# A change to a kernel

A Trainium2 kernel in raw Bass. Each change is traced through the code before it is run; then its result is given, and at the end why.

## The inputs

From the reference program:

~~~python
kernel_name = 'mk_gnn_ffn_d1_gnn_r8_9b7e7c'
~~~

The reference program's inputs, by name, type and shape:

~~~text
x: float32 [1250, 768]
src: int32 [21250]
dst: int32 [21250]
L0_gnn_W1: float32 [1024, 768]
L0_gnn_att_src1: float32 [8, 128]
L0_gnn_att_dst1: float32 [8, 128]
L0_gnn_b1: float32 [1024]
L0_gnn_W2: float32 [768, 1024]
L0_gnn_att_src2: float32 [1, 768]
L0_gnn_att_dst2: float32 [1, 768]
L0_gnn_b2: float32 [768]
L0_ffn_fc1_w: float32 [384, 768]
L0_ffn_fc1_b: float32 [384]
L0_ffn_fc2_w: float32 [768, 384]
L0_ffn_fc2_b: float32 [768]
L0_ffn_gate_pair: float32 [6, 2, 768]
L0_ffn_atom_in_w: float32 [5, 384, 768]
L0_ffn_atom_in_b: float32 [5, 384]
L0_ffn_atom_out_w: float32 [5, 768, 384]
L0_ffn_atom_out_b: float32 [5, 768]
L0_ffn_balance_bias: float32 [6, 2]
~~~

## The kernel

This version passes the check below. Parts that the changes do not touch are left out, as marked.

~~~python
from contextlib import ExitStack
import concourse.bass as bass
from concourse import mybir
F32 = mybir.dt.float32
F32R = mybir.dt.float32r
F16 = mybir.dt.float16
I32 = mybir.dt.int32
ACT = mybir.ActivationFunctionType
ALU = mybir.AluOpType
RMAX = bass.bass_isa.ReduceOp.max
N, D = 1250, 768
H, C = 8, 128
HC = H * C
FH = 384
NE = 21250
NP = 125
NT = N // NP
NG = NT // 2
GW = 2 * NP
# ... lines 20 to 22 left out
SUB = 5
NW = NT * SUB
WD = N // NW
# ... lines 26 to 29 left out
KD, KC, KF = D // 128, HC // 128, FH // 128
HALF = D // 2
NCLS, NATOM = 6, 5
TOK = 32
QW = D // 4
UNIT0, PIECE = 256, 128
UNITS = [range(0, 8), range(8, NATOM * KF)]
SLOPE = 0.2
EPS = 1e-16
LN_EPS = 1e-5
# ... lines 40 to 45 stand in the diff
TBANK = [0, 1, 6, 7, 0]
TFREE = [0, -3, -2, -1, 1]
ATOM_SRC = [(0, 3), (0, 4), (1, 3), (1, 4), (2, 3), (2, 4)]
# ... lines 49 to 51 left out
    engine.nop(nofuse=True)
def freed(engine, semaphore, value):
    if not (isinstance(value, int) and value <= 0):
        engine.wait_ge(semaphore, value)
# ... lines 56 to 60 left out
def gnn_ffn_kernel(nc, x, src_cols, dst_cols, dst_rows, W1, W1T, as1T, ad1T, b1c, W2, W2T, as2T, ad2T,
                   b2, fc1T, fc1b, fc2T, fc2b, gate_pair, atom_inT, atom_inb, atom_outT, atom_outb,
                   balance, out):
    h1_d = nc.dram_tensor("h1_scratch", (N, HC), F32).ap()
    row_d = nc.dram_tensor("src_logit_rows", (H, 2, N), F32).ap()
    lc_d = nc.dram_tensor("log_count_scratch", (N, N), F32).ap()
    ctx = ExitStack()
    with ctx:
        def sb(name, shape, dt=F32, where=ctx):
            return where.enter_context(nc.sbuf_tensor(name, shape, dt))
        def sem(name):
            return ctx.enter_context(nc.semaphore(name))
        ident = sb("ident", [128, 128])
        zeros16 = sb("zeros16", [NP, 128], F16)
        att1 = sb("att1", [C, 2, H])
        att2 = sb("att2", [128, 2, KD])
        attz = sb("attz", [C, H, 2 * H])
        watt1 = sb("watt1", [128, KD, 2 * H])
        watt2 = sb("watt2", [128, KC, 2])
        nad1 = sb("nad1", [NP, H, NT])
        nad2 = sb("nad2", [NP, NT])
        b1_sb = sb("b1_sb", [C, H])
        fc1b_sb = sb("fc1b_sb", [128, KF])
# ... lines 84 to 89 stand in the diff
        w_ctx.close()
        w_ctx = ExitStack()
        w2n_sb = sb("w2n_sb", [128, KD, HC], F32, w_ctx)
        w_ctx.close()
        w_ctx = ExitStack()
        atom_w = [sb(f"atom_w{i}", [128, KD * FH], F32, w_ctx) for i in range(2)]
# ... lines 96 to 111 left out
        pad0 = sb("pad0", [NP, 6 * N], F32, early)
# ... lines 113 to 140 left out
        LC = sb("LC", [NP, NT, N])
        p1 = ExitStack()
        iota2 = sb("iota2", [CE, SUB * NP, 2], F16, p1)
        gcol = sb("gcol", [CE, COLS], F32, p1)
        r16 = sb("r16", [CE, COLS], F16, p1)
        g16 = [sb(f"g16_{p}", [CE, COLS], F16, p1) for p in range(2)]
        hotk = [sb(f"hotk{w}", [CE, TRIP, NP, 2], F16, p1) for w in range(SUB)]
        hotr = [sb(f"hotr{w}", [CE, TRIP, GW, 2], F16, p1) for w in range(SUB)]
        LCw = [sb(f"LCw{p}", [NP, SUB * GW], F32, p1) for p in range(2)]
        stats = [sb(f"stats{p}", [NP, 2, 6], F32, p1) for p in range(2)]
        mv = [sb(f"mv{p}", [NP, 2], F32, p1) for p in range(2)]
        var = [sb(f"var{p}", [NP, 1], F32, p1) for p in range(2)]
        rstd = [sb(f"rstd{p}", [NP, 1], F32, p1) for p in range(2)]
# ... lines 154 to 164 stand in the diff
        whole.close()
        xT_lo = [sb(f"xT_lo{p}", [128, KD, NP], F32R, p1) for p in range(2)]
        xT_lo_first = sb("xT_lo_first", [128, KD, NP], F32R, p1)
        h1st = [sb(f"h1st{p}", [NP, HC], F32, p1) for p in range(2)]
        rows1 = sb("rows1", [H, 2, N], F32, p1)
        tile_rows = [sb(f"tile_rows{p}", [2 * H, NP], F32, p1) for p in range(2)]
        p1.close()
        p3 = ExitStack()
        asb = [sb("asb0", [128, 2, N], F32, p3), None]
        L = [sb(f"L{r}", [NP, N], F32, p3) for r in range(4)]
        asb[1] = sb("asb1", [128, 2, N], F32, p3)
# ... lines 176 to 184 left out
        wrow2 = sb("wrow2", [2, HC], F32, p3)
        PT = [sb(f"PT{s}", [NP, NT, GW], F32, p3) for s in range(2)]
        hT = sb("hT", [C, H, N], F32, p3)
# ... lines 188 to 193 left out
        fc1_sb = sb("fc1_sb", [128, KD, FH], F32, p4)
# ... lines 195 to 203 left out
        L5 = [sb(f"L5_{j}", [NP, N], F32, p4) for j in range(2)]
        LCt = [sb(f"LCt{j}", [NP, N], F32, p4) for j in range(2)]
        asb2 = sb("asb2", [NP, 2, N], F32, p4)
# ... lines 207 to 218 left out
        tokT = sb("tokT", [128, KD, TOK], F32, p4)
# ... lines 220 to 233 left out
        yT = sb("yT", [128, KD, 2, NP], F32, p4)
        gT = sb("gT", [128, KF, GW], F32, p4)
        atom_w.append(sb("atom_w2", [128, KD * FH], F32, p4))
# ... lines 237 to 240 left out
        bank = [ctx.enter_context(nc.psum_tensor(f"bank{b}", [128, 512], F32)) for b in range(8)]
# ... lines 242 to 246 left out
        wattp, watt_done = sem("wattp"), sem("watt_done")
        x_in = [sem(f"x_in{p}") for p in range(2)]
        stat_step, rstd_ready, xn_ready, xt_full, xT_ready = (
            sem(n) for n in ("stat_step", "rstd_ready", "xn_ready", "xt_full", "xT_ready"))
        logit_full, logit_rows, column_full, logit_done, h1_full, h1_out = (
# ... lines 252 to 257 stand in the diff
        hot_ready = [sem(f"hot_ready{w}") for w in range(SUB)]
        hot_used = [sem(f"hot_used{w}") for w in range(SUB)]
# ... lines 260 to 263 left out
        as1c_out, row1_full, row1_out = sem("as1c_out"), sem("row1_full"), sem("row1_out")
# ... lines 265 to 293 left out
        w1_hi_done, w1_lo_done, xT_lo_done = sem("w1_hi_done"), sem("w1_lo_done"), sem("xT_lo_done")
# ... lines 295 to 297 left out
        def _(sp):
# ... lines 299 to 304 left out
            def store_lc(t):
                sp.wait_ge(lc_done, t + 1)
                flat = lc_d.rearrange("n m -> (n m)")[t * NP * N:(t + 1) * NP * N]
# ... lines 308 to 338 left out
            def load_logits(q, h):
                row = row_d[ds(h, 1), :, :].rearrange("a b n -> a (b n)")
                sp.dma_start(asb[q][:, :, :].rearrange("p b n -> p (b n)"), row.to_broadcast([128, 2 * N])
# ... lines 342 to 348 stand in the diff
            for p in range(2):
                sp.wait_ge(h1_stored[p], TWO * (NG - 1))
            sp.wait_ge(xn_ready, NT)
            for a, b in ROWS:
                sp.dma_start(h1s[0][a:b, 0:8, :], h1_d[0:FIRST, 0:C].rearrange("(s p) c -> p s c", p=NP)[a:b, :, :]
# ... lines 354 to 358 left out
            for a, b in ROWS:
                sp.dma_start(h1s[0][a:b, 8:NT, :], h1_d[FIRST:N, 0:C].rearrange("(s p) c -> p s c", p=NP)[a:b, :, :]
                             ).then_inc(head_in[0], 16)
            load_lc(9)
            sp.wait_ge(rows_stored, 32)
# ... lines 364 to 367 left out
            for k in range(KD):
# ... lines 369 to 397 left out
            def load_atom(s):
# ... lines 399 to 401 left out
                sp.dma_start(atom_w[s % 3][:, :].rearrange("p (k n) -> p k n", k=KD if s < NATOM else KF),
# ... lines 403 to 407 left out
            sp.dma_start(b2_sb[:, :], b2.to_broadcast([128, D])).then_inc(bias_in, 16)
            sp.dma_start(fc2b_sb[:, :], fc2b.to_broadcast([128, D])).then_inc(bias_in, 16)
# ... lines 410 to 415 left out
            for r, rows in enumerate(([r for _, r in ATOM_SRC], [l for l, _ in ATOM_SRC])):
                for n in range(0, NCLS):
                    sp.dma_start(bo[n:n + 1, r, :], atom_outb[rows[n]:rows[n] + 1, :]).then_inc(cls_in, 16)
# ... lines 419 to 438 left out
        def _(pool):
            pool.memset(ident[:, :], 0.0).then_inc(consts_made, 1)
            pool.wait_ge(consts_made, 1)
            pool.affine_select(out=ident[:, :], in_=ident[:, :], compare_op=ALU.not_equal, fill=1.0,
# ... lines 443 to 458 left out
            def scale_of(t):
# ... lines 460 to 463 left out
                freed(pool, xn_ready, t - 1)
                pool.tensor_tensor(rstd[p][:, :], var[p][:, :], powers[:, 0:1], ALU.pow).then_inc(rstd_ready, 1)
                pool.wait_ge(rstd_ready, t + 1)
                pool.tensor_scalar(nmr[p][:, :], mv[p][:, 0:1], rstd[p][:, 0:1], -1.0, ALU.mult, ALU.mult
                                   ).then_inc(nmr_ready, 1)
# ... lines 469 to 479 stand in the diff
                    pool.dma_start(x5[j][a:b, :], x[t * NP + a:t * NP + b, :]).then_inc(x5_in[j], 16)
            def add_biases(i):
# ... lines 482 to 506 left out
        def _(act):
            for a, b in ROWS:
# ... lines 509 to 515 stand in the diff
                p = t % 2
                act.wait_ge(nmr_ready, t + 1)
                freed(act, xt_full, t - 1)
                act.activation(xn[p][:, :], xin[p][:, :], ACT.Identity, bias=nmr[p][:, 0:1],
                               scale=rstd[p][:, 0:1]).then_inc(xn_ready, 1)
            def rows_turned(t):
                p = t % 2
                act.wait_ge(xt_full, t + 1)
                freed(act, h1_full, t - 1)
                act.copy(xT[p][:, 0:4, :], bank[3][:, 0:4 * NP].rearrange("p (k n) -> p k n", k=4))
                act.copy(xT[p][:, 4:6, :], bank[4][:, 0:2 * NP].rearrange("p (k n) -> p k n", k=2))
                act.copy(xT_hi[p][:, 0:4, :], bank[3][:, 0:4 * NP].rearrange("p (k n) -> p k n", k=4))
                act.copy(xT_hi[p][:, 4:6, :], bank[4][:, 0:2 * NP].rearrange("p (k n) -> p k n", k=2)
                         ).then_inc(xT_ready, 1)
            def log_counts(t):
                act.wait_ge(cnt_full, t + 1)
                freed(act, lc_stored[t % 2], TWO * (t // 2))
                for b in range(3):
                    c0, c1 = b * 2 * GW, min((b + 1) * 2 * GW, SUB * GW)
                    last = act.activation(LCw[t % 2][:, c0:c1], bank[b][0:NP, 0:c1 - c0], ACT.Ln,
                                          bias=tiny[:, 0:1], scale=2.0)
                last.then_inc(ln_done, 1)
# ... lines 538 to 545 stand in the diff
                for a, b in ROWS:
                    act.dma_start(h1_d[t * NP + a:t * NP + b, :], h1st[t % 2][a:b, :]).then_inc(h1_stored[t % 2], 16)
            act.wait_ge(consts_made, 4)
# ... lines 549 to 552 left out
                    act.dma_start(xin[t % 2][a:b, :], x[t * NP + a:t * NP + b, :]).then_inc(x_in[t % 2], 16)
            normalise(0)
            rows_turned(0)
# ... lines 556 to 569 stand in the diff
                    if i + 3 < NT:
                        load_x(i + 3)
                if i + 1 < NT:
                    log_counts(i + 1)
# ... lines 574 to 588 left out
            def evac(hh, k, first=False, last=False):
# ... lines 590 to 593 left out
                for b in range(5):
# ... lines 595 to 597 left out
                    act.copy(PT[(k - lag) % 2][:, 2 * b:2 * b + 2, :],
                             bank[TBANK[b]][0:NP, 0:2 * GW].rearrange("p (s n) -> p s n", s=2)
                             ).then_inc(tb_evac, 1)
            def rdb_copy(hh, k, first=False, last=False):
# ... lines 602 to 608 left out
                elif k == lag:
                    for p in range(2):
                        act.wait_ge(h1_stored[p], TWO * NG)
                    act.wait_ge(rows_stored, 32)
                i = (k - lag) % 2
                act.copy(rdb[i][:, :], bank[4 + i][:, 0:GW]).then_inc(rdb_ready, 1)
# ... lines 615 to 635 left out
                step(0, k, first=True)
            with act.Fori(1, H // 2) as hh:
                for k in range(2 * NG):
# ... lines 639 to 645 stand in the diff
                act.copy(w2_hi[:, k, :], w2_sb[:, k, :]).then_inc(w2_hi_done, 1)
            for k in range(2 * NG + 1, 2 * NG + 4):
                step(H // 2 - 1, k, last=True)
# ... lines 649 to 653 left out
            def tile_of_hT(p, i):
                freed(act, h2_full, 2 * i + (p - 1))
                act.copy(h1Tt_hi[p][:, :, :], hT[:, :, ds((2 * i + p) * NP, NP)]).then_inc(tile_ready, 1)
            def h2_out(p, i):
                act.wait_ge(h2_full, 2 * i + (p + 1))
                act.copy(h2[:, ds(2 * i + p, 1), 0:HALF].rearrange("p t n -> p (t n)"),
# ... lines 660 to 672 left out
            def evac_5(i, first=False):
                for b in range(5):
# ... lines 675 to 677 left out
                    act.copy(PT5[:, 2 * b:2 * b + 2, :],
                             bank[b % 2][0:NP, 0:2 * GW].rearrange("p (s n) -> p s n", s=2)).then_inc(t5_evac, 1)
            def ffn_5(i, tokens=False):
                for c in range(3):
                    act.wait_ge(y_full, 3 * i + c + 1)
                    act.copy(yT[:, 2 * c:2 * c + 2, :, :], bank[(c + 1) % 2][:, 0:2 * GW]
                             .rearrange("p (k j n) -> p k j n", k=2, j=2)).then_inc(y_evac, 1)
                if tokens:
                    act.wait_ge(y_evac, 3)
                    act.copy(tokT[:, :, :], yT[:, :, 0, 0:TOK]).then_inc(tokT_done, 1)
# ... lines 688 to 692 left out
            def units_out(part):
                for c in range(0, len(UNITS[part]), 4):
                    rows, at0 = TOK * min(4, len(UNITS[part]) - c), c // 4 * PIECE
                    last = act.copy(pre[0:rows, at0:at0 + PIECE], bank[7][0:rows, UNIT0 + at0:UNIT0 + at0 + PIECE])
                last.then_inc(pre_done, 1)
            def hidden_of_atoms(part):
                act.wait_ge(units_turned, part + 1)
                for c, u in enumerate(UNITS[part]):
                    at0 = HALF + TOK * (c % 4)
                    g = act.activation(hid[:, u, :], bank[6 + c // 4][:, at0:at0 + NCLS], ACT.Gelu,
# ... lines 703 to 729 left out
        def _(pe):
            def spans_turned():
                pe.wait_ge(consts_made, 2)
                pe.wait_ge(span_step, 5)
                pe.transpose(bank[2][0:2 * NW, 0:NS], vv[:, :], ident[0:NS, 0:NS]).then_inc(span_turned, 1)
                pe.wait_ge(span_step, 6)
                pe.transpose(bank[2][0:1, 128:128 + 2 * NW], vm[:, :], ident[0:2 * NW, 0:2 * NW]
                             ).then_inc(span_turned, 1)
            def count_edges(t):
# ... lines 739 to 741 left out
                freed(pe, ln_done, t)
# ... lines 743 to 759 left out
                                   start=False, stop=True, skip_group_check=True)
                mm.then_inc(cnt_full, 1)
# ... lines 762 to 806 stand in the diff
                        logit_products(NT - 1)
# ... lines 808 to 824 stand in the diff
                for c in range(4):
                    mm = pe.matmul(bank[5][32 * c:32 * c + 2 * H, 0:QW], attz[:, h, :], w1n_sb[:, h, c * QW:(c + 1) * QW],
# ... lines 827 to 829 left out
            pe.wait_ge(watt_done, 1)
            for k in range(KD):
# ... lines 832 to 845 stand in the diff
                products(i)
                if i + 2 < NT:
                    count_edges(i + 2)
            def turn_bank(hh, k, b, first=False, last=False):
# ... lines 850 to 855 left out
                if first and k == lag and b == 2:
                    pe.wait_ge(h1_out, NT)
                if not (first and k == lag and b < 4):
                    pe.wait_ge(tb_evac, NG * n + TFREE[b])
                for s in range(2):
                    for j in range(2):
                        mm = pe.transpose(bank[TBANK[b]][0:NP, (2 * s + j) * NP:(2 * s + j + 1) * NP],
                                          L[(2 * (k - lag) + j) % 4][:, (2 * b + s) * NP:(2 * b + s + 1) * NP],
                                          ident[0:NP, 0:NP])
# ... lines 865 to 883 left out
            def spread(hh, k, first=False, last=False):
# ... lines 885 to 891 left out
                for j in range(2):
                    t = 2 * g + j
                    mm = pe.transpose(bank[4 + (k - lag) % 2][:, j * NP:(j + 1) * NP],
                                      rden[q][:, t:t + 1].to_broadcast([NP, C]), ident[0:NP, 0:NP])
# ... lines 896 to 905 left out
            for k in range(2 * NG):
                if k == 6:
                    pe.wait_ge(w2n_in, 16 * KD)
                    pe.wait_ge(att_in, 16 * 2)
                    pe.wait_ge(rdb_ready, k - 2)
                    for m in range(KD):
                        for c in range(4):
                            mm = pe.matmul(bank[5][32 * c:32 * c + 2, 0:256], att2[:, :, m], w2n_sb[:, m, c * 256:(c + 1) * 256],
# ... lines 914 to 920 stand in the diff
                        mm = pe.transpose(bank[5][:, 2 * c:2 * (c + 1)], wrow2[:, c * 128:(c + 1) * 128],
# ... lines 922 to 928 stand in the diff
                    step(hh, k)
            for k in range(2 * NG, 2 * NG + 2):
# ... lines 931 to 934 left out
            def second_features(p, i):
                pe.wait_ge(tile_ready, 2 * i + (p + 1))
                freed(pe, h2a_done, 2 * i + (p - 1))
                freed(pe, h2b_done, 2 * i + (p - 1))
                for part, (rows, weights, split) in enumerate(((h1Tt_hi, w2_hi, w2_hi_done), (h1Tt_hi, w2_lo, w2_lo_done),
                                                               (h1Tt_lo, w2_hi, None))):
                    if part == 2:
                        pe.wait_ge(tile_lo_done, 2 * i + (p + 1))
                    for k in range(KC):
                        if part < 2 and p == 0 and isinstance(i, int) and i == 0:
                            pe.wait_ge(split, k + 1)
                        for b, (c0, w) in enumerate(((0, HALF), (HALF, HALF + 2))):
                            mm = pe.matmul(bank[2 * p + b][0:NP, 0:w], rows[p][:, k, :], weights[:, k, c0:c0 + w],
                                           start=(part == 0 and k == 0), stop=(part == 2 and k == KC - 1))
                mm.then_inc(h2_full, 1)
            def spread_logits(p, i):
                pe.wait_ge(h2b_done, 2 * i + (p + 1))
                freed(pe, row_out, 2 * i + (p - 1))
                pe.transpose(bank[4 + p][0:NP, 0:NP], as2c[p][:, 0:1].to_broadcast([NP, NP]), ident[0:NP, 0:NP]
# ... lines 954 to 966 left out
            for k in range(KC):
                mm = pe.matmul(bank[6][0:NP, 0:GW], watt2[:, k, 0:1].to_broadcast([128, NP]), hT[:, k, N - GW:N],
# ... lines 969 to 975 left out
            def turn_5(i):
                pe.wait_ge(exp5, i + 1)
                for b in range(5):
# ... lines 979 to 984 left out
                    for s in range(2):
                        for j in range(2):
                            mm = pe.transpose(bank[b % 2][0:NP, (2 * s + j) * NP:(2 * s + j + 1) * NP],
                                              L5[j][:, (2 * b + s) * NP:(2 * b + s + 1) * NP], ident[0:NP, 0:NP])
                    mm.then_inc(t5_full, 1)
            def turn_units(part):
                pe.wait_ge(pre_done, part + 1)
                for c in range(0, len(UNITS[part]), 4):
                    rows, at0 = TOK * min(4, len(UNITS[part]) - c), c // 4 * PIECE
                    mm = pe.transpose(bank[6 + c // 4][:, HALF:HALF + rows], pre[0:rows, at0:at0 + PIECE],
                                      ident[0:rows, 0:rows])
                mm.then_inc(units_turned, 1)
            def aggregate_5(i, j):
                if j == 0:
                    pe.wait_ge(t5_evac, 5 * i + 5)
                freed(pe, x2_done[j], i)
# ... lines 1001 to 1007 left out
            def turn_y(i):
                pe.wait_ge(y_ready, 2 * i + 2)
                for c in range(3):
# ... lines 1011 to 1015 left out
                    for kk in range(2):
                        for j in range(2):
                            k = 2 * c + kk
                            mm = pe.transpose(bank[(c + 1) % 2][:, (2 * kk + j) * NP:(2 * kk + j + 1) * NP],
                                              y5[j][:, k * 128:(k + 1) * 128], ident[0:NP, 0:NP])
                    mm.then_inc(y_full, 1)
            def atom_units(part):
                pe.wait_ge(tokT_done, 1)
                units = UNITS[part]
                for c in range(0, len(units), 4):
# ... lines 1026 to 1028 left out
                    for k in range(KD):
                        for q, u in enumerate(four):
                            a, m = u // KF, u % KF
                            w = atom_w[a % 3][:, :].rearrange("p (k n) -> p k n", k=KD)
                            at0 = UNIT0 + c // 4 * PIECE
                            mm = pe.matmul(bank[7][TOK * q:TOK * (q + 1), at0:at0 + PIECE], tokT[:, k, :],
                                           w[:, k, m * PIECE:(m + 1) * PIECE], start=(k == 0), stop=(k == KD - 1))
                mm.then_inc(atom_used, (2, NATOM - 2)[part])
            def ffn_up(i, part=None):
                pe.wait_ge(y_evac, 3 * i + 3)
                freed(pe, out_done[1], i)
                if part is not None:
                    atom_units(part)
                for m in range(KF):
                    for k in range(KD):
                        mm = pe.matmul(bank[6 + m // 2][:, (m % 2) * GW:(m % 2 + 1) * GW],
                                       fc1_sb[:, k, m * 128:(m + 1) * 128],
                                       yT[:, k, :, :].rearrange("p j n -> p (j n)"),
                                       start=(k == 0), stop=(k == KD - 1))
# ... lines 1048 to 1079 left out
            for i in range(1, NG):
# ... lines 1081 to 1086 left out
                ffn_up(i - 1, part={1: 0, 2: 1}.get(i))
# ... lines 1088 to 1099 left out
        def _(dve):
            def statistics(t):
# ... lines 1102 to 1107 left out
                freed(dve, nmr_ready, t - 1)
# ... lines 1109 to 1121 left out
            dve.scalar_tensor_tensor(a3[:, :], tlo[:, :], cmax[:, 0:1], a2[:, :], ALU.is_le, ALU.mult
                                     ).then_inc(span_step, 1)
            dve.wait_ge(span_step, 4)
            dve.tensor_scalar(vv[:, 0:NW], a3[:, :], cidx[:, 0:1], None, ALU.mult)
            dve.tensor_scalar(vv[:, NW:2 * NW], a3[:, :], cidx[:, 1:2], None, ALU.mult).then_inc(span_step, 1)
# ... lines 1127 to 1129 left out
            dve.tensor_scalar(qa[:, :], srcf[:, :], 1.0 / GW, 0.5 / GW - 0.5, ALU.mult, ALU.add).then_inc(edge_step, 1)
# ... lines 1131 to 1141 left out
            dve.scalar_tensor_tensor(r16[:, 0:NCH], qc[:, :], -float(GW), srcf[:, :], ALU.mult, ALU.add
                                     ).then_inc(edge_step, 1)
            dve.scalar_tensor_tensor(gcol[:, 0:NCH], dstf[:, :], float(SUB), qc[:, :], ALU.mult, ALU.add
# ... lines 1145 to 1149 left out
            wide = lambda v: v[:, :].unsqueeze(2).to_broadcast([1, NT, SUB])
# ... lines 1151 to 1155 left out
            then(dve.tensor_scalar(flat(nf), first, 1.0, -1.0, ALU.max, ALU.mult))
            then(dve.tensor_reduce(st[:, :], nf[:, :, :], mybir.AxisListType.X, ALU.min))
            then(dve.tensor_tensor(off[0][:, :, :], nf[:, :, :], wide(st), ALU.subtract))
            then(dve.tensor_scalar(flat(off[1]), flat(off[0]), 7.0, None, ALU.min))
            then(dve.tensor_tensor(sw[:, :, :], off[1][:, :, :], wide(st), ALU.add))
            then(dve.tensor_tensor(flat(need[0]), last, flat(sw), ALU.subtract))
            then(dve.tensor_scalar(flat(need[1]), flat(need[0]), 1.0 / TRIP, (1.0 - NS) / TRIP, ALU.mult, ALU.add))
# ... lines 1163 to 1167 left out
            then(dve.scalar_tensor_tensor(packed[:, NT:2 * NT], run[4][:, 8:18], 32.0, run[0][:, 9:19],
                                          ALU.mult, ALU.add))
            dve.wait_ge(consts_made, 12)
            then(dve.tensor_tensor(offw[:, :, :], off[1][:, :, :],
                                   eights[:, :].unsqueeze(1).to_broadcast([1, NT, SUB]), ALU.mult))
            then(dve.tensor_reduce(offs[:, :], offw[:, :, :], mybir.AxisListType.X, ALU.add))
            then(dve.scalar_tensor_tensor(packed[:, 0:NT], st[:, :], 2.0 ** 15, offs[:, :], ALU.mult, ALU.add))
# ... lines 1175 to 1182 left out
            def one_hots(t, starts, trips):
# ... lines 1184 to 1187 left out
                with dve.Fori(0, count) as c:
                    for w in range(SUB):
# ... lines 1190 to 1192 left out
                        dve.tensor_tensor(hotr[w][:, :, :, :],
                                          iota2[:, 0:GW, :].unsqueeze(1).to_broadcast([CE, TRIP, GW, 2]),
                                          r16[:, ds(2 * pair, 2 * TRIP)].rearrange("p (q j) -> p q j", j=2)
                                          .unsqueeze(2).to_broadcast([CE, TRIP, GW, 2]), ALU.is_equal)
                        dve.tensor_tensor(hotk[w][:, :, :, :],
                                          iota2[:, w * NP:(w + 1) * NP, :].unsqueeze(1).to_broadcast([CE, TRIP, NP, 2]),
                                          g16[t % 2][:, ds(2 * pair, 2 * TRIP)].rearrange("p (q j) -> p q j", j=2)
                                          .unsqueeze(2).to_broadcast([CE, TRIP, NP, 2]), ALU.is_equal
                                          ).then_inc(hot_ready[w], 1)
                if t + 1 < NT:
                    local_rows(t + 1)
                    return plan_of(t + 1)
            def mend(t):
# ... lines 1206 to 1215 stand in the diff
                                  ).then_inc(logit_rows, 1)
            def rows_lower(t):
                p = t % 2
                dve.wait_ge(xT_ready, t + 1)
                low = xT_lo[p] if t else xT_lo_first
# ... lines 1221 to 1238 stand in the diff
                    r = dve.tensor_copy(wrow2[:, c * 256:(c + 1) * 256], bank[5][32 * c:32 * c + 2, 0:256])
                r.then_inc(watt_done, 1)
            def watt2_out():
                dve.wait_ge(wattp, 4)
                both = bank[5][:, 0:2 * KC].rearrange("p (k c) -> p k c", k=KC)
                dve.tensor_copy(watt2[:, :, :], both).then_inc(watt_done, 1)
                dve.tensor_copy(w2_sb[:, :, D:D + 2], both).then_inc(watt_done, 1)
            statistics(1)
            dve.wait_ge(edge_step, 6)
            local_rows(0)
            dve.wait_ge(plan_ready, 1)
            dve.wait_ge(consts_made, 14)
# ... lines 1251 to 1258 stand in the diff
            spread = attz[:, :, :].rearrange("c h m -> c (h m)")
            for side in range(2):
                at0 = side * H
                dve.tensor_copy(spread[:, at0:at0 + (2 * H + 1) * (H - 1) + 1:2 * H + 1], att1[:, side, :]
# ... lines 1263 to 1265 left out
            dve.wait_ge(wattp, 1)
            for c in range(4):
                r = dve.tensor_copy(wrow1[:, c * QW:(c + 1) * QW], bank[5][32 * c:32 * c + 2 * H, 0:QW])
# ... lines 1269 to 1283 stand in the diff
                    mend(i + 1)
            dve.wait_ge(cnt_full, NT)
# ... lines 1286 to 1292 stand in the diff
                if last:
                    return
                q, g, n, h = at(hh, k, 0)
                if g == 0:
# ... lines 1297 to 1300 left out
                    dve.tensor_copy(nadh[q][:, :], nad1[:, ds(h, 1), :].rearrange("p h t -> p (h t)")
                                    ).then_inc(nadh_done, 1)
                    dve.wait_ge(nadh_done, h + 1)
                for j in range(2):
# ... lines 1305 to 1309 left out
                    dve.scalar_tensor_tensor(L[r][:, :], asb[q][0:NP, 1, :], nadh[q][:, t:t + 1], asb[q][0:NP, 0, :],
# ... lines 1311 to 1321 left out
                dve.tensor_scalar(nm[q][:, 2 * g:2 * g + 2], mx[q][:, 2 * g:2 * g + 2], FLOOR, -1.0,
                                  ALU.max, ALU.mult).then_inc(nm_ready, 1)
# ... lines 1324 to 1333 left out
            def multiply(hh, k, first=False, last=False):
# ... lines 1335 to 1343 left out
                dve.tensor_tensor(tmp[i][:, :], bank[2 + i][:, 0:GW], rdb[i][:, :], ALU.mult).then_inc(mul_done, 1)
# ... lines 1345 to 1357 left out
            def w2_lower(ks):
                for k in ks:
                    dve.wait_ge(w2_hi_done, k + 1)
                    dve.tensor_tensor(w2_lo[:, k, :], w2_sb[:, k, :], w2_hi[:, k, :].bitcast(F32), ALU.subtract
# ... lines 1362 to 1369 left out
            def h2_out(p, i):
# ... lines 1371 to 1374 left out
                dve.tensor_scalar(nad2[:, ds(t, 1)], last[0:NP, HALF + 1:HALF + 2], SLOPE - 1.0, None, ALU.mult)
                dve.tensor_copy(h2[:, ds(t, 1), HALF:D].rearrange("p t n -> p (t n)"), last[0:NP, 0:HALF]
                                ).then_inc(h2b_done, 1)
            def row_of(source, t, start, width):
                dve.wait_ge(row_full, t + 1)
                dve.tensor_copy(asb2[:, 0, ds(start, width)], source[0:NP, 0:width])
                dve.tensor_scalar(asb2[:, 1, ds(start, width)], source[0:NP, 0:width], SLOPE, None, ALU.mult
# ... lines 1382 to 1384 left out
            def tile_lower(p, i):
                dve.wait_ge(tile_ready, 2 * i + (p + 1))
                dve.tensor_tensor(h1Tt_lo[p][:, :, :], hT[:, :, ds((2 * i + p) * NP, NP)],
                                  h1Tt_hi[p][:, :, :].bitcast(F32), ALU.subtract).then_inc(tile_lo_done, 1)
# ... lines 1389 to 1403 left out
            row_of(bank[6], NT - 2, N - GW, GW)
# ... lines 1405 to 1409 left out
            def logits_5(i, first=False):
# ... lines 1411 to 1424 left out
                dve.tensor_scalar(nm5[:, :], mx5[:, :], FLOOR, -1.0, ALU.max, ALU.mult).then_inc(nm5_ready, 1)
            def norm_5(i, j, first=False):
# ... lines 1427 to 1432 left out
                for b in range(2):
                    c = slice(b * HALF, (b + 1) * HALF)
                    s = dve.scalar_tensor_tensor(x2[j][:, c], bank[2 + 2 * j + b][0:NP, 0:HALF], rden5[:, j:j + 1],
                                                 x5[j][:, c], ALU.mult, ALU.add)
# ... lines 1437 to 1449 left out
                dve.tensor_scalar(y5[j][:, :], x2[j][:, :], mv5[j][:, 0:1], rstd5[j][:, 0:1],
                                  ALU.subtract, ALU.mult).then_inc(y_ready, 1)
# ... lines 1452 to 1590 left out
~~~

## The check

Each version is built for the chip and then run in the instruction-level simulator with its race detector on. The run must end, and the outputs must be finite and agree with the reference within bounds. A version can fail by a data race, a semaphore race, a deadlock, NaN or inf, wrong values, a read of memory that it has not written, or a refusal by the build. The simulator fills memory that was never written with NaN and refuses most reads of bytes that still belong to an earlier tile. The race detector takes semaphore waits and drains, with what follows from them, as order. Queue order serves between TensorE's matmuls and transposes, except in the row-tile case below; on another engine it does not order a compute instruction's write after an earlier compute instruction's read, whatever the distance. It also counts as data races, when nothing orders them, two engines on one PSUM bank and 32-partition quadrant, reads included; two matmuls from different row tiles of one tiling mode into one bank and quadrant; and two Pool instructions in which different Q7 cores both read or both write the same 16 partitions, the cores being counted from each operand's start partition. A wait on an engine's compute instruction covers its earlier compute instructions. Most reads of SBUF or PSUM bytes last written under another tensor's name are refused, padding included.

## Change 1, to the kernel above

~~~diff
--- before.py
+++ after.py
@@ -40,6 +40,14 @@
 NORM_EPS = 1e-12
 FLOOR = -1e29
 FIRST = 8 * NP
+FUSED = NT - 2
+ROWT = FUSED - 1
+ROWN = ROWT * NP
+WH = HC + 2 * H
+THIRDS = ((6, 0, 352), (7, 352, 704), (5, 704, WH))
+HALVES = ((6, 0, 512), (7, 512, HC))
+LOGIT0 = HC - 704
+TURNED = 256
 CUT = 112
 ROWS = ((0, CUT), (CUT, NP))
 TWO = 16 * len(ROWS)
@@ -84,6 +92,7 @@
         tiny = sb("tiny", [NP, 1])
         powers = sb("powers", [NP, 4])
         as1c = sb("as1c", [NP, 2])
+        asc = [sb(f"asc{p}", [NP, H]) for p in range(2)]
         plan = sb("plan", [1, 2 * NT], I32)
         w_ctx = ExitStack()
         w1n_sb = sb("w1n_sb", [C, H, D], F32, w_ctx)
@@ -154,11 +163,11 @@
         nmr = [sb(f"nmr{p}", [NP, 1], F32, p1) for p in range(2)]
         xin = [sb(f"xin{p}", [NP, D], F32, p1) for p in range(2)]
         xn = [sb(f"xn{p}", [NP, D], F32, p1) for p in range(2)]
-        w1_hi = sb("w1_hi", [128, KD, HC], F32R, p1)
+        w1_hi = sb("w1_hi", [128, KD, WH], F32R, p1)
         whole = ExitStack()
-        w1_sb = sb("w1_sb", [128, KD, HC], F32, whole)
+        w1_sb = sb("w1_sb", [128, KD, WH], F32, whole)
         whole.close()
-        w1_lo = sb("w1_lo", [128, KD, HC], F32R, p1)
+        w1_lo = sb("w1_lo", [128, KD, WH], F32R, p1)
         xT_hi = [sb(f"xT_hi{p}", [128, KD, NP], F32R, p1) for p in range(2)]
         whole = ExitStack()
         xT = [sb(f"xT{p}", [128, KD, NP], F32, whole) for p in range(2)]
@@ -252,6 +261,7 @@
             sem(n) for n in ("logit_full", "logit_rows", "column_full", "logit_done", "h1_full", "h1_out"))
         h1_stored = [sem(f"h1_stored{p}") for p in range(2)]
         rows_stored = sem("rows_stored")
+        col_done, rows_full, rows_out = sem("col_done"), sem("rows_full"), sem("rows_out")
         span_step, span_turned, edge_step, plan_ready = (
             sem(n) for n in ("span_step", "span_turned", "edge_step", "plan_ready"))
         plan_step, g16_set = sem("plan_step"), sem("g16_set")
@@ -342,7 +352,7 @@
                              ).then_inc(asb_in[q], 16)
             sp.wait_ge(rows_stored, 16)
             sp.wait_ge(cnt_full, NT)
-            sp.dma_start(asb[0][:, :, 0:FIRST], row_d[0:1, :, 0:FIRST].to_broadcast([128, 2, FIRST])
+            sp.dma_start(asb[0][:, :, 0:ROWN], row_d[0:1, :, 0:ROWN].to_broadcast([128, 2, ROWN])
                          ).then_inc(asb_first, 16)
             store_lc(8)
             load_lc(7)
@@ -469,11 +479,12 @@
             pool.wait_ge(powers_set, 2)
             for t in range(NT):
                 scale_of(t)
-            pool.wait_ge(logit_rows, FIRST // NP)
-            pool.dma_start(row_d[:, :, 0:FIRST], rows1[:, :, 0:FIRST]).then_inc(rows_stored, 16)
-            pool.wait_ge(logit_rows, NT)
+            pool.wait_ge(rows_out, ROWT)
+            pool.dma_start(row_d[:, :, 0:ROWN], rows1[:, :, 0:ROWN]).then_inc(rows_stored, 16)
+            pool.wait_ge(rows_out, FUSED)
+            pool.wait_ge(logit_rows, NT - FUSED)
             pool.wait_ge(rows_stored, 16)
-            pool.dma_start(row_d[:, :, FIRST:N], rows1[:, :, FIRST:N]).then_inc(rows_stored, 16)
+            pool.dma_start(row_d[:, :, ROWN:N], rows1[:, :, ROWN:N]).then_inc(rows_stored, 16)
             def load_x5(i, j):
                 t = 2 * i + j
                 for a, b in ROWS:
@@ -509,7 +520,7 @@
                 act.dma_start(srci[a:b, :], src_cols[a:b, :]).then_inc(edges_in, 16)
             act.wait_ge(edges_in, 3 * TWO)
             for k in range(0, KD, 3):
-                act.dma_start(w1_sb[:, k:k + 3, :], W1T.rearrange("(k p) n -> p k n", p=128)[:, k:k + 3, :]
+                act.dma_start(w1_sb[:, k:k + 3, 0:HC], W1T.rearrange("(k p) n -> p k n", p=128)[:, k:k + 3, :]
                               ).then_inc(w1_in[k // 3], 16)
             act.dma_start(w1n_sb[:, :, :], W1.rearrange("(h c) d -> c h d", c=C)).then_inc(w1n_in, 16)
             def normalise(t):
@@ -538,8 +549,9 @@
             def features_out(t):
                 act.wait_ge(h1_full, t + 1)
                 freed(act, h1_stored[t % 2], TWO * (t // 2))
-                for half in range(2):
-                    c = act.copy(h1st[t % 2][:, half * 512:(half + 1) * 512], bank[6 + half][0:NP, :])
+                for b, c0, c1 in (THIRDS if t < FUSED else HALVES):
+                    c1 = min(c1, HC)
+                    c = act.copy(h1st[t % 2][:, c0:c1], bank[b][0:NP, 0:c1 - c0])
                 c.then_inc(h1_out, 1)
             def store_h1(t):
                 act.wait_ge(h1_out, t + 1)
@@ -556,14 +568,14 @@
             for k in range(KD):
                 if k % 3 == 0:
                     act.wait_ge(w1_in[k // 3], 16)
-                act.copy(w1_hi[:, k, :], w1_sb[:, k, :]).then_inc(w1_hi_done, 1)
+                act.copy(w1_hi[:, k, 0:HC], w1_sb[:, k, 0:HC]).then_inc(w1_hi_done, 1)
             normalise(1)
             rows_turned(1)
             log_counts(0)
             normalise(2)
+            log_counts(1)
             features_out(0)
             load_x(4)
-            log_counts(1)
             for i in range(1, NT):
                 if i > 1:
                     features_out(i - 1)
@@ -639,7 +651,7 @@
                     step(hh, k)
             step(H // 2 - 1, 2 * NG, last=True)
             act.wait_ge(w2_in, 16)
-            act.wait_ge(watt_done, 5)
+            act.wait_ge(watt_done, 6)
             act.wait_ge(tb_full, NG * NG * H)
             act.wait_ge(stt_done, NT * H)
             for k in range(KC):
@@ -762,45 +774,61 @@
             def turn(t):
                 pe.wait_ge(xn_ready, t + 1)
                 freed(pe, xT_ready, t)
+                freed(pe, rows_out, t - 2)
                 for k in range(KD):
                     b, c = (3, k) if k < 4 else (4, k - 4)
                     mm = pe.transpose(bank[b][:, c * NP:(c + 1) * NP], xn[t % 2][:, k * 128:(k + 1) * 128],
                                       ident[0:NP, 0:NP])
                 mm.then_inc(xt_full, 1)
             def logit_products(t):
+                j = t - FUSED
                 pe.wait_ge(xT_ready, t + 1)
-                freed(pe, logit_done, t)
+                if j == 0:
+                    pe.wait_ge(h1_out, FUSED)
+                    pe.wait_ge(col_done, FUSED)
+                freed(pe, logit_done, j)
                 for k in range(KD):
                     mm = pe.matmul(bank[5][0:2 * H, 0:NP], watt1[:, k, :], xT[t % 2][:, k, :],
                                    start=(k == 0), stop=(k == KD - 1))
                 mm.then_inc(logit_full, 1)
             def logit_columns(t):
-                pe.wait_ge(logit_rows, t + 1)
+                pe.wait_ge(logit_rows, t - FUSED + 1)
                 alone(pe)
                 pe.transpose(bank[5][0:NP, 128:128 + 2 * H], tile_rows[t % 2][:, :], ident[0:2 * H, 0:2 * H]
                              ).then_inc(column_full, 1)
+            def logit_turn(t):
+                pe.wait_ge(col_done, t + 1)
+                pe.wait_ge(xT_ready, t + 3)
+                pe.transpose(bank[4][0:H, TURNED:TURNED + NP], asc[t % 2][:, :], ident[0:NP, 0:NP]
+                             ).then_inc(rows_full, 1)
             def spread_last(j):
                 pe.wait_ge(as1c_out, j + 1)
                 pe.wait_ge(xT_ready, NT)
+                if j == 0:
+                    pe.wait_ge(col_done, FUSED)
+                    pe.transpose(bank[3][0:NP, NP:2 * NP], asc[ROWT % 2][:, 0:1].to_broadcast([NP, NP]), ident[0:NP, 0:NP])
+                else:
+                    pe.wait_ge(rows_out, FUSED)
                 pe.transpose(bank[3 + j][0:NP, 0:NP], as1c[:, j:j + 1].to_broadcast([NP, NP]), ident[0:NP, 0:NP]
                              ).then_inc(row1_full, 1)
-            def products(t, parts=(0, 1, 2)):
+            def products(t, parts=(0, 1, 2), pieces=None):
                 freed(pe, h1_out, t)
+                if t < FUSED:
+                    freed(pe, col_done, t)
                 low = xT_lo if t else [xT_lo_first]
                 for part, (rows, weights) in enumerate(((xT_hi, w1_hi), (xT_hi, w1_lo), (low, w1_hi))):
                     if part not in parts:
                         continue
                     if part == 2:
                         pe.wait_ge(xT_lo_done, t + 1)
-                    for half in range(2):
+                    for b, c0, c1 in pieces or (THIRDS if t < FUSED else HALVES):
                         for k in range(KD):
-                            if t == 0 and half == 0 and part < 2:
+                            if t == 0 and b == 6 and part < 2:
                                 pe.wait_ge((w1_hi_done, w1_lo_done)[part], k + 1)
-                            mm = pe.matmul(bank[6 + half][0:NP, :], rows[t % 2][:, k, :],
-                                           weights[:, k, half * 512:(half + 1) * 512],
+                            mm = pe.matmul(bank[b][0:NP, 0:c1 - c0], rows[t % 2][:, k, :], weights[:, k, c0:c1],
                                            start=(part == 0 and k == 0), stop=(part == 2 and k == KD - 1))
-                    if 0 < t < NT - 2 and part == 1:
-                        logit_columns(t)
+                    if 0 < t <= FUSED and part == 1:
+                        logit_turn(t - 1)
                     if t == NT - 2 and part == 0:
                         logit_columns(t)
                     if t == NT - 2 and part == 1:
@@ -808,17 +836,17 @@
                         spread_last(0)
                     if t == NT - 1 and part == 0:
                         spread_last(1)
-                if parts[-1] == 2:
+                if t > 0 or pieces == THIRDS[2:]:
                     mm.then_inc(h1_full, 1)
             spans_turned()
             turn(0)
             pe.wait_ge(xT_ready, 1)
-            products(0, parts=(0,))
+            products(0, parts=(0,), pieces=THIRDS[:2])
             pe.wait_ge(consts_made, 14)
             pe.wait_ge(plan_ready, 1)
             count_edges(0)
             turn(1)
-            products(0, parts=(1, 2))
+            products(0, parts=(1, 2), pieces=THIRDS[:2])
             pe.wait_ge(w1n_in, 16)
             pe.wait_ge(attz_set, 3)
             for h in range(H):
@@ -832,14 +860,13 @@
                 mm = pe.transpose(bank[5][:, 256 + 2 * H * k:256 + 2 * H * (k + 1)], wrow1[:, k * 128:(k + 1) * 128],
                                   ident[0:2 * H, 0:2 * H])
             mm.then_inc(wattp, 1)
-            pe.wait_ge(watt_done, 2)
-            logit_products(0)
+            pe.wait_ge(watt_done, 3)
+            products(0, pieces=THIRDS[2:])
             count_edges(2)
-            logit_columns(0)
             for i in range(1, NT):
-                if i < NT - 1:
+                if i == NT - 2:
                     logit_products(i)
-                else:
+                if i == NT - 1:
                     logit_columns(i)
                 if i < NT - 1:
                     turn(i + 1)
@@ -914,7 +941,7 @@
                                            start=(m == 0), stop=(m == KD - 1))
                     mm.then_inc(wattp, 1)
                 if k == 7:
-                    pe.wait_ge(watt_done, 3)
+                    pe.wait_ge(watt_done, 4)
                 if k == 8:
                     pe.wait_ge(rdb_ready, k - 2)
                     for c in range(KC):
@@ -922,7 +949,7 @@
                                           ident[0:2, 0:2])
                     mm.then_inc(wattp, 1)
                 if k == 9:
-                    pe.wait_ge(watt_done, 5)
+                    pe.wait_ge(watt_done, 6)
                 step(0, k, first=True)
             with pe.Fori(1, H // 2) as hh:
                 for k in range(2 * NG):
@@ -1206,10 +1233,20 @@
                 dve.wait_ge(ln_done, t + 1)
                 v = LCw[t % 2][:, :]
                 dve.scalar_tensor_tensor(v, v, 1e30, v, ALU.mult, ALU.min).then_inc(lc_done, 1)
+            def column_out(t):
+                dve.wait_ge(h1_out, t + 1)
+                freed(dve, rows_full, t - 1)
+                dve.tensor_copy(asc[t % 2][:, :], bank[5][0:NP, LOGIT0:LOGIT0 + H])
+                dve.tensor_scalar(nad1[:, :, t], bank[5][0:NP, LOGIT0 + H:LOGIT0 + 2 * H], SLOPE - 1.0, None, ALU.mult
+                                  ).then_inc(col_done, 1)
+            def rows_of(t):
+                dve.wait_ge(rows_full, t + 1)
+                turned = bank[4][0:H, TURNED:TURNED + NP]
+                dve.tensor_copy(rows1[:, 0, t * NP:(t + 1) * NP], turned)
+                dve.tensor_scalar(rows1[:, 1, t * NP:(t + 1) * NP], turned, SLOPE, None, ALU.mult).then_inc(rows_out, 1)
             def logits_out(t):
                 p = t % 2
-                dve.wait_ge(logit_full, t + 1)
-                freed(dve, column_full, t - 1)
+                dve.wait_ge(logit_full, t - FUSED + 1)
                 dve.tensor_copy(tile_rows[p][:, :], bank[5][0:2 * H, 0:NP])
                 dve.tensor_copy(rows1[:, 0, t * NP:(t + 1) * NP], bank[5][0:H, 0:NP])
                 dve.tensor_scalar(rows1[:, 1, t * NP:(t + 1) * NP], bank[5][0:H, 0:NP], SLOPE, None, ALU.mult
@@ -1221,18 +1258,19 @@
                 dve.tensor_tensor(low[:, :, :], xT[p][:, :, :], xT_hi[p][:, :, :].bitcast(F32), ALU.subtract
                                   ).then_inc(xT_lo_done, 1)
             def logit_columns_out(t):
-                dve.wait_ge(column_full, t + 1)
-                if t >= NT - 2:
-                    j = t - (NT - 2)
-                    dve.tensor_copy(as1c[:, j:j + 1], bank[5][0:NP, 128:129]).then_inc(as1c_out, 1)
+                j = t - FUSED
+                dve.wait_ge(column_full, j + 1)
+                dve.tensor_copy(as1c[:, j:j + 1], bank[5][0:NP, 128:129]).then_inc(as1c_out, 1)
                 dve.tensor_scalar(nad1[:, :, t], bank[5][0:NP, 128 + H:128 + 2 * H], SLOPE - 1.0, None, ALU.mult
                                   ).then_inc(logit_done, 1)
             def row_last(j):
                 dve.wait_ge(row1_full, j + 1)
-                at0 = FIRST + j * NP
-                dve.tensor_copy(asb[0][0:NP, 0, at0:at0 + NP], bank[3 + j][0:NP, 0:NP])
-                dve.tensor_scalar(asb[0][0:NP, 1, at0:at0 + NP], bank[3 + j][0:NP, 0:NP], SLOPE, None, ALU.mult
-                                  ).then_inc(row1_out, 1)
+                spread_tiles = ((ROWT, NP), (FUSED, 0)) if j == 0 else ((NT - 1, 0),)
+                for t, c0 in spread_tiles:
+                    dve.tensor_copy(asb[0][0:NP, 0, t * NP:(t + 1) * NP], bank[3 + j][0:NP, c0:c0 + NP])
+                    r = dve.tensor_scalar(asb[0][0:NP, 1, t * NP:(t + 1) * NP], bank[3 + j][0:NP, c0:c0 + NP], SLOPE, None,
+                                          ALU.mult)
+                r.then_inc(row1_out, 1)
             def wrow2_out():
                 dve.wait_ge(wattp, 3)
                 for c in range(4):
@@ -1251,8 +1289,8 @@
             ahead = one_hots(0, *plan_of(0))
             for k in range(KD):
                 dve.wait_ge(w1_hi_done, k + 1)
-                dve.tensor_tensor(w1_lo[:, k, :], w1_sb[:, k, :], w1_hi[:, k, :].bitcast(F32), ALU.subtract
-                                  ).then_inc(w1_lo_done, 1)
+                dve.tensor_tensor(w1_lo[:, k, 0:HC], w1_sb[:, k, 0:HC], w1_hi[:, k, 0:HC].bitcast(F32),
+                                  ALU.subtract).then_inc(w1_lo_done, 1)
             rows_lower(0)
             dve.wait_ge(attz_set, 1)
             dve.wait_ge(att1_in, 16 * 2)
@@ -1269,15 +1307,25 @@
             r.then_inc(watt_done, 1)
             mend(0)
             dve.wait_ge(wattp, 2)
-            dve.tensor_copy(watt1[:, :, :], bank[5][:, 256:256 + 2 * H * KD].rearrange("p (k c) -> p k c", k=KD)
-                            ).then_inc(watt_done, 1)
+            turned = bank[5][:, 256:256 + 2 * H * KD].rearrange("p (k c) -> p k c", k=KD)
+            dve.tensor_copy(watt1[:, :, :], turned)
+            dve.tensor_copy(w1_hi[:, :, HC:WH], turned).then_inc(watt_done, 1)
+            dve.wait_ge(watt_done, 2)
+            dve.tensor_tensor(w1_lo[:, :, HC:WH], turned, w1_hi[:, :, HC:WH].bitcast(F32), ALU.subtract
+                              ).then_inc(watt_done, 1)
             for i in range(NT):
-                logits_out(i)
+                if 0 < i <= FUSED:
+                    column_out(i - 1)
+                if i >= FUSED:
+                    logits_out(i)
                 if i > 0:
                     rows_lower(i)
                 if i + 2 < NT:
                     ahead = one_hots(i + 2, *ahead)
-                logit_columns_out(i)
+                if i >= FUSED:
+                    logit_columns_out(i)
+                if 0 < i <= FUSED:
+                    rows_of(i - 1)
                 if i + 3 < NT:
                     statistics(i + 3)
                 if i + 1 < NT:
@@ -1286,7 +1334,7 @@
             for j in range(2):
                 row_last(j)
             dve.wait_ge(row1_out, 2)
-            dve.wait_ge(logit_done, NT)
+            dve.wait_ge(logit_done, NT - FUSED)
             dve.wait_ge(cnt_full, NT)
             dve.wait_ge(xt_full, NT)
             def logits(hh, k, first=False, last=False):
~~~

### Trace

1. The diff in order.
- Constants: FUSED=8, ROWT=7, ROWN=875, WH=1040. THIRDS gives bank 6 columns 0:352, bank 7 352:704, bank 5 704:1040. LOGIT0=320, TURNED=256.
- `asc` added; `w1_hi`, `w1_sb`, `w1_lo` widen to 1040; semaphores `col_done`, `rows_full`, `rows_out`.
- SP: the first `asb[0]` load covers 0:875. Pool: both row stores are resplit at 875, with new waits.
- ACT: `w1_sb`/`w1_hi` are sliced 0:HC, `features_out` copies by pieces, `log_counts(1)` moves before `features_out(0)`, the `watt_done` wait becomes 6.
- PE: `turn`, `logit_products`, `logit_columns`, `logit_turn`, `spread_last`, `products` and the prologue change; `watt_done` waits become 3, 4, 6.
- DVE: `column_out`, `rows_of`, `logits_out`, `logit_columns_out`, `row_last`, weight tails, the loop and the `logit_done` wait change.

2. Shapes. Bank 5 takes 1040-704=336 fp32 columns and banks 6 and 7 take 352 each, all within 512. Logits start at 1024-704=320, so `asc` reads 320:328 and `nad1` 328:336. `turned` in bank 4 spans 256:381; `turn` uses 0:250 there. All fit.

3. Weight tails. `w1_lo` takes the place of the closed `w1_sb`. Are unwritten or foreign bytes read? Both have row length 1040, so the in-place subtract over 0:HC lines up per k. Columns 1024:1040 of `w1_sb` are never read; `w1_lo[:, :, HC:WH]` is written from `turned` under its own name. `w1_hi[:, :, HC:WH]` is written by DVE, and its bitcast read follows `dve.wait_ge(watt_done, 2)`. The subtract has one PSUM input, which the Trainium skill's PSUM page allows. PE reads the tails after `pe.wait_ge(watt_done, 3)`, which also frees bank 5 of the DVE reads of `turned`.

4. `watt_done` counts: wrow1 1, `w1_hi` tail 2, `w1_lo` tail 3, `wrow2_out` 4, `watt2_out` 5 and 6. The waits 3, 4, 6 and 6 match, and one engine makes every increment.

5. Tile 0. The calls are parts (0,) and (1,2) on banks 6 and 7, then all parts on bank 5. `h1_full` is raised only if `t > 0 or pieces == THIRDS[2:]`, so once. Each bank gets one start at part 0, k 0, with no foreign write to that bank during its group. The third piece skips the k waits, but PE has already waited both weight semaphores to 6 and `xT_lo_done` to 1.

6. Does the prologue lock? ACT's `log_counts(1)` needs `cnt_full` 2. `count_edges(1)` is in omitted lines; the old `count_edges(2)` after the watt stage implies it comes earlier. `count_edges(1)` needs `ln_done` 1, from `log_counts(0)`, earlier on ACT. DVE's `mend(0)` needs the same, then `wattp` 2, then gives `watt_done` 3. PE finishes tile 0, ACT runs `features_out(0)`, and `count_edges(2)` finds `ln_done` 2. DVE iteration 0 does `one_hots(2)` and `mend(1)`, both served. No cycle is found.

7. Bank 5 in a middle trip, t=4. `products(4)` waits `h1_out`≥4 and `col_done`≥4. ACT's last copy in `features_out(3)` is the bank 5 one, with the increment; `column_out(3)` waits `h1_out`≥4, so the ACT and DVE reads do not meet. `col_done` follows the second DVE read. PE then writes: ordered throughout.

8. Bank 4 at t=4. `turn(5)` waits `rows_out`≥3, that is `rows_of(2)`, whose `logit_turn(2)` ran in `products(3)`. ACT reads bank 4 in `rows_turned(5)`. `logit_turn(3)` waits `xT_ready`≥6, which is that read's completion, and `col_done`≥4. DVE reads after `rows_full`≥4, and `turn(6)` waits `rows_out`≥4. First trip: `turn(2)` asks 0, and nothing was turned before. Last: `turn(9)` asks 7, reached through `products(7)`.

9. Could the `xT_ready`≥t+2 wait inside `products(t)` block? `turn(t+1)` is issued before `products(t)`, and `rows_turned(t+1)` needs `h1_full`≥t, met by `products(t-1)`. The position of `rows_turned` in ACT's loop is omitted, but the passing code already waited `xT_ready`≥10 inside `products(8)`, so at that trip ACT reaches it without `h1_full` 9; one loop body serves every trip.

10. DVE order at i=4: `column_out(3)`, `rows_lower(4)`, `one_hots(6)`, `rows_of(3)`. `one_hots(6)` may block on `count_edges(6)`, which PE runs after `products(4)`. That product needs directly from DVE only `col_done` 4 and `xT_lo_done` 5, both issued earlier. `rows_full` 4 has come by then. `statistics(7)` needs `load_x(7)`, after `features_out(3)`. It flows.

11. `asc` reuse: `column_out(t)` waits `rows_full`≥t-1, the transpose of tile t-2. `asc[1]` last holds tile 7 and nothing overwrites it before `spread_last(0)`, which waits `col_done` 8.

12. `xT` under `xT_lo`: does removing `logit_products` for t<8 expose a refused read? `rows_lower(t)` reads `xT` after `xT_ready`, and nothing later reads that tile as `xT`. For 8 and 9, `logits_out` waits `logit_full` 1 or 2 before `rows_lower`, so PE has read. ACT's overwrite two tiles on waits `h1_full`.

13. Tail. At i=8, `logit_products(8)` waits `h1_out` 8 and `col_done` 8, freeing bank 5. DVE gives `logit_rows` 1; `logit_columns(8)` in part 0 gives `column_full` 1, then `as1c_out` 1 and `logit_done` 1. Part 1 does `logit_turn(7)`, `logit_products(9)` with `logit_done`≥1, then `spread_last(0)`. Tile 9: `logit_rows` 2, `column_full` 2, `as1c_out` 2, `logit_done` 2. The removed `freed(dve, column_full, t - 1)` guarded `tile_rows`; each slot is now used once.

14. Bank 3 receives tile 7 at 125:250 and tile 8 at 0:125 after `xT_ready` 10. `spread_last(1)` uses bank 4 after `rows_out` 8, from `rows_of(7)` in DVE iteration 8. `row_last` reads both pieces after `row1_full`; the matching `asb[0]` columns are 875:1000, 1000:1125 and 1125:1250. SP fills 0:875, so there is no gap or overlap.

15. `asb[0]` lies over the early `p1` buffers. Can DVE write them while hot tiles are read? `row1_full` follows `count_edges(9)` on PE, and PE's hot waits cover the DVE reads of those inputs. It closes by the rule that a wait on an engine's compute instruction covers its earlier compute instructions.

16. Row stores: `rows_out` 7 covers tiles 0 to 6; `rows_out` 8 plus `logit_rows` 2 covers 7 to 9. The second DMA waits `rows_stored` 16, so the counts stay separate. `nad1` columns 0 to 7 are covered by `logit_done`≥2, an increment later on DVE than all of them.

17. Space. `p1` grows 768 bytes and the base 64; the total cannot be formed. Tensors after `w1_hi` move up 384 to 768 bytes relative to `p3`; the lines placing `h1s` and its neighbours are omitted. The first `h1s[0]` load waits for `xn`, whose place relative to `p3` is unchanged, and the shift moves `h1st` and `rows1` away from lower `p3` tensors. No fault is shown.

18. Values: `asc` takes the first H columns and `nad1` the second H times SLOPE-1, as before. The three-part split product keeps the small terms that the features already rely on.

19. No fault appears. The riskiest new access is `logit_turn` into bank 4 between ACT and DVE reads; `pe.wait_ge(xT_ready, t + 3)` and `freed(pe, rows_out, t - 2)` close it. The remaining doubt is space and the omitted overlays. The forecast is a pass.

Verdict before the run: it passes the check (chance of passing: 84 in 100).

### Result

The version passed the check. It also gave the right result on a Trainium2 chip.

## Why change 1 passed

A near version failed with a data race:

~~~text
PsumBankConflict: PSUM bank conflict (core 0): DVE READ(bank5) and the earlier Activation READ(bank5) both use PSUM bank 5, partitions 0-31, and nothing orders them: the earlier instruction is Activation instruction #32 and engine DVE is only synchronized with Activation instructions through #29.
Prior Instruction I-546 : ACT TensorCopy out=[dt.float32@h1st0_set+704:[[1024, 125], [1, 320]]] in=[dt.float32@bank5_set:[[512, 125], [1, 320]]]  update:S[h1_out]++1
Current Instruction I-5829 : DVE TensorCopy wait:S[h1_full]>=1 out=[dt.float32@asc0_set:[[8, 125], [1, 8]]] in=[dt.float32@bank5_set+320:[[512, 125], [1, 8]]] 
~~~

From that version to this one:

~~~diff
--- before.py
+++ after.py
@@ -814,5 +814,6 @@
             def products(t, parts=(0, 1, 2), pieces=None):
                 freed(pe, h1_out, t)
-                freed(pe, col_done, t)
+                if t < FUSED:
+                    freed(pe, col_done, t)
                 low = xT_lo if t else [xT_lo_first]
                 for part, (rows, weights) in enumerate(((xT_hi, w1_hi), (xT_hi, w1_lo), (low, w1_hi))):
@@ -1234,5 +1235,5 @@
                 dve.scalar_tensor_tensor(v, v, 1e30, v, ALU.mult, ALU.min).then_inc(lc_done, 1)
             def column_out(t):
-                dve.wait_ge(h1_full, t + 1)
+                dve.wait_ge(h1_out, t + 1)
                 freed(dve, rows_full, t - 1)
                 dve.tensor_copy(asc[t % 2][:, :], bank[5][0:NP, LOGIT0:LOGIT0 + H])
~~~

The easiest place to break is bank 5 after a fused product. ACT copies feature columns 0:320 out of it, and DVE copies the logits beside them, starting at column 320. The columns are disjoint, but both reads use one bank and the same quadrants. The rule comes from the message, and the Trainium skill's PSUM page agrees: two engines reading one bank and quadrant at once collide, and disjoint columns do not help.

`dve.wait_ge(h1_out, t + 1)` in `column_out` keeps them apart. `features_out` copies banks 6, 7 and 5 in that order, and only the last copy carries `h1_out`, so DVE starts after ACT's bank 5 read. PE's next overwrite waits for both `h1_out` and `col_done`.

The near version waited on `h1_full` there. That is PE's signal, and it releases ACT and DVE together. Its message names this pair: ACT instruction I-546 reads 320 columns of bank 5 and updates `h1_out`, while DVE instruction I-5829 waits for `h1_full` ≥ 1 and reads 8 columns from 320. DVE was ordered only through ACT instruction #29, not #32. Changing the awaited semaphore supplies that missing edge. The other hunk does not bear on this race: without `if t < FUSED`, `products(9)` would wait for `col_done` 9, while `column_out` raises it only to 8.

The trace in hindsight. The forecast was right. Step 7 decided it: it ordered the ACT and DVE reads of bank 5 through `h1_out`≥4, which is the pair that the near version left open, and the next PE write through `col_done`≥4. The recount agrees on `watt_done` 3, 4, 6, 6, on logits at 320:336, on `turn(5)` asking `rows_out`≥3, and on growth of 768 plus 64 bytes. Steps 6, 9 and 17 rested partly on left-out lines: the place of `count_edges(1)`, the place of `rows_turned` in ACT's loop, and the space and overlays. The passing check settles these for this build: it fits, it ends, and no overlay is misread. The chip run separately gave the right result.

To carry over. When a change places a second result in a PSUM bank and quadrants that another engine also evacuates, check that the second reader is ordered after the first reader's completion and not only after the matmul, even where the columns are disjoint.
